# A change to a kernel

A Trainium2 kernel in Tile for eight cores. Each change is traced through the code before it is run; then its result is given, and at the end why.

## The inputs

From the reference program:

~~~python
kernel_name = 'mk_macaron_d1_jaxref_r8_930874'
~~~

The reference program's inputs, by name, type and shape, before any split over the cores:

~~~text
L0_attn_x: bfloat16 [32, 256, 128]
L0_attn_W_qkv: bfloat16 [128, 384]
L0_attn_W_out: bfloat16 [128, 128]
L0_ffn_router_w: bfloat16 [8, 128]
L0_ffn_w1: bfloat16 [128, 1536]
L0_ffn_w2: bfloat16 [1536, 128]
~~~

## The kernel

This version passes the check below.

~~~python
import numpy as np
import concourse.bass as bass
from concourse import mybir
F16 = mybir.dt.float16
BF = mybir.dt.bfloat16
F32 = mybir.dt.float32
ALU = mybir.AluOpType
AF = mybir.ActivationFunctionType
NB = 4
T = 256
WIDTHS = [128] * 4 + [256] * 4
CHUNK_EXPERT = [e for e in range(8) for _ in range(WIDTHS[e] // 128)]
NCH = len(CHUNK_EXPERT)
SUM_SCALE = 1.0 / T
H_SCALE = 0.5
Y_SCALE = 0.5 / H_SCALE ** 2
ORDER = """
    X0 W0 X0 W0 R10 RW W1 RW W2 W1 RW xT W2 H100 RW Y100 RW H102 xT H100 R10 W R10 W R10 H102 H100 H105 W H105 R10 R10
    setup R10 R10 H103 R10 setup H102 R10 H105 H101 R10 R11 H103 H101 R11 W R10 H103 R11 H104 H101 H113 R10 R11 H104
    T1000 R11 R11 T1010 R11 R11 R10 H113 R10 H104 H112 T1000 R10 H112 R11 R11 H110 R10 R11 R10 H110 R10 H114 H112 R10
    T1001 R10 R11 H114 R10 R11 H120 T1010 R11 R11 H123 D1011 H120 T1001 T1011 H123 D1000 R11 H114 H115 T1011 H125 H110
    R11 T1000 H115 T1010 T1001 R11 R11 T1011 H120 R11 H115 H111 F100 R11 W H125 W H111 AT0 Y110 H113 R11 AT0 H125 H122
    H111 AT0 H134 AT0 H122 T1110 AT0 D1101 H134 AT0 T1111 T1110 AT0 D1201 H133 H123 T1100 H134 T1111 H133 AT0 H121 AT0
    T1100 H124 T1101 H121 H122 H133 H124 T1100 H121 T1110 T1101 H132 H124 AT0 T1200 AT0 T1201 AT0 T1200 H132 T1101
    D1200 T1201 T1111 AT0 T1211 D1210 F110 AT0 T1210 AT0 AT0 T1211 H132 AT1 Y120 T1200 AT1 H130 AT0 T1210 AT1 H131 AT1
    AT0 D1300 AT0 H130 T1210 D1310 AT0 T1201 H130 AT1 T1211 H131 AT0 AT1 H135 F120 AT1 AT0 H131 AT2 Y130 H135 AT0 AT1
    AT2 T1300 AT0 T1310 H135 AT1 AT2 W AT0 W W AT2 T1300 AT0 W AT1 AT1 AT0 AT1 T1300 AT2 T1310 H203 H201 H203 R20 R20
    AT1 AT2 T1310 R20 H203 AT1 H204 H201 R20 T1311 AT1 AT1 H204 H200 AT2 H201 T1301 R20 R20 AT1 H200 H202 R20 T1311
    R20 AT1 AT1 H202 H200 H205 T1301 R20 AT2 W H205 AT1 T1301 R20 H202 T1311 H205 T2010 F130 R20 T2000 AT1 AT2 T2010
    AT1 H204 Y200 AT3 R20 AT2 W R20 AT1 W R20 W AT2 AT3 W W R20 AT1 AT2 AT3 R20 R20 T2011 AT3 AT1 AT3 R20 AT2 AT3 AT1
    R20 AT3 AT2 W W R20 W AT2 AT1 D2010 T2000 AT3 AT2 H212 D2001 T2011 H214 AT3 T2000 T2010 H212 AT2 AT3 R21 R21 AT3
    T2001 H214 AT3 R21 H215 H214 T2001 H213 H212 R21 AT2 AT3 AT2 H213 R21 T2001 R21 AT3 T2011 H215 R21 AT3 H213 R21 W
    AT2 W R21 AT3 H210 H211 F200 R21 H210 AT2 AT3 H215 Y210 AT2 R21 H211 R21 AT3 R21 AT3 AT2 W R21 F200 AT3 H210 AT2
    T2101 R21 T2111 AT2 T2101 R21 R21 H211 AT3 AT2 T2111 R21 AT3 R21 T2100 AT2 R21 T2110 AT3 D2110 T2100 H225 T2110
    H222 D2101 R22 H225 T2100 H222 T2110 D2111 AT3 T2101 H225 R22 R22 H224 H222 AT3 T2111 R22 H224 H223 R22 R22 AT3
    R22 H223 R22 H220 H224 AT3 R22 H220 F210 H221 R22 R23 Y220 H221 R22 R23 F210 H223 H220 H233 R22 R22 H232 H233 R22
    W R22 W H232 R22 H221 H233 H235 T2211 R23 R22 R22 H232 H235 H231 R22 R23 R22 T2211 T2201 R23 H235 D2210 H231 R23
    H230 R23 T2201 D2211 T2200 H230 R23 H234 T2200 H231 R23 T2210 H234 W H230 R23 T2200 T2210 R23 H234 R23 T2310 R23
    R23 T2311 R23 T2310 R23 T2210 R23 R23 T2311 T2201 R23 T2211 R23 T2300 T2310 D2311 F220 T2301 T2300 F220 Y231 T2310
    T2301 T2300 T2311 W W F231 D2301 W Y230 T2300 F231 T2301 F230 F230
""".split()
POOL_SQUARES = """
    H100 H102 H103 H104 H110 H112 H113 H120 H122 H132 H134 H135 H200 H201 H202 H203 H204 H210 H212 H213 H215 H221 H222
    H223 H224 H231
""".split()
ACT_HALVES = """
    T1000 T1011 T1101 T1200 T1201 T1210 T1300 T1310 T2001 T2010 T2101 T2110 T2111 T2210 T2211 T2301 T2311
""".split()
DVE_COPIES = """
    AT2.8 AT3.26 F120.0 F200.0 H100.1 H102.1 H103.1 H113.1 H115.1 H122.1 H125.1 H132.1 H135.1 H204.1 H211.1 H220.1
    H222.1 RW.1 RW.3 W0.1 W1.1 X0.1
""".split()
POOL_STEPS = """
    AT0.9 AT1.9 AT3.9 R10.18 R20.16 R21.16 R23.16
""".split()
SPLIT_KVQ = """
    AT0
""".split()
def input_shard_spec():
    return {"L0_attn_x": (("core_a", "core_b", "hbm"), None, None)}
def _const_f16():
    ident = np.eye(128, dtype=np.float32)
    inv = 1.0 / 500000.0 ** (np.arange(0, 8, 2, dtype=np.float32) / 8)
    t = 2 * np.arange(128)[:, None] + np.arange(2)[None, :]
    ang = t.astype(np.float32)[:, :, None] * inv[None, None, :]
    ang = np.tile(np.concatenate([ang, ang], -1), (1, 1, 16))
    cos, sin = np.cos(ang), np.sin(ang) * np.tile(np.repeat([-1.0, 1.0], 4), 16)
    sc = 8 ** -0.5
    cs = np.concatenate([cos * sc, cos, sin * sc, sin], -1).reshape(128, 1024)
    c = np.arange(128)
    blk = (c[:, None] // 8 == c[None, :] // 8) * SUM_SCALE
    return np.concatenate([ident, ident / Y_SCALE, cs, blk, blk, np.ones((128, 256))], 1).astype(np.float16)
def kernel(tc, ins, outs):
    nc = tc.nc
    x, out = ins["L0_attn_x"], outs[0]
    with (
        tc.sbuf_pool(name="const", bufs=1) as cp,
        tc.sbuf_pool(name="work", bufs=1) as wp,
        tc.sbuf_pool(name="keep", bufs=1) as kp,
        tc.psum_pool(name="ph", bufs=2) as ph,
        tc.psum_pool(name="pt", bufs=2) as pt,
        tc.psum_pool(name="pm", bufs=1) as pm,
    ):
        nc.scalar.preload_act_table_set("natural_log_exp_and_others")
        w1 = cp.tile([128, 1536], BF, name="w1")
        cb = cp.tile([128, 258], BF, name="cb")
        nc.vector.memset(cb[:, 128:256], 1.0)
        nothing = nc.gpsimd.to_reg(0.0)
        nc.gpsimd.affine_select(cb[:, 0:128], cb[:, 128:256], [[1, 128]], ALU.is_equal, nothing, base=0, channel_multiplier=-1)
        nc.vector.tensor_scalar(cb[:, 128:256], cb[:, 0:128], -1.0 / 128, None, ALU.add)
        nc.vector.memset(cb[:, 256:258], 1.0 / 128)
        identb, center, onesb = cb[:, 0:128], cb[:, 128:256], cb[:, 256:257]
        x_sb = kp.tile([128, NB, 2, 128], BF, name="x_sb")
        xv = x[:, :, :].rearrange("b (p n) d -> p b n d", n=2)
        nc.sync.dma_start(out=x_sb[:, 0:2], in_=xv[:, 0:2])
        nc.scalar.dma_start(out=w1[:, 0:512], in_=ins["L0_ffn_w1"][:, 0:512])
        nc.sync.dma_start(out=w1[:, 512:1536], in_=ins["L0_ffn_w1"][:, 512:1536])
        rw = cp.tile([8, 128], BF, name="rw")
        nc.sync.dma_start(out=rw[:], in_=ins["L0_ffn_router_w"][:, :])
        const = cp.tile([128, 1792], F16, name="const")
        cdram = nc.inline_tensor(_const_f16(), name="ctab")
        nc.sync.dma_start(out=const[:, 0:256], in_=cdram[:, 0:256])
        nc.sync.dma_start(out=x_sb[:, 2:4], in_=xv[:, 2:4])
        ident, identy = const[:, 0:128], const[:, 128:256]
        cs = const[:, 256:1280].rearrange("p (n c) -> p n c", n=2)
        kvmask = const[:, 1280:1792]
        w2 = cp.tile([128, NCH, 128], BF, name="w2")
        nc.sync.dma_start(out=w2[:], in_=ins["L0_ffn_w2"].rearrange("(c p) d -> p c d", p=128))
        wqkv = cp.tile([128, 384], BF, name="wqkv")
        nc.sync.dma_start(out=wqkv[:], in_=ins["L0_attn_W_qkv"][:, :])
        nc.sync.dma_start(out=const[:, 256:1792], in_=cdram[:, 256:1792])
        wout = cp.tile([128, 128], BF, name="wout")
        nc.sync.dma_start(out=wout[:], in_=ins["L0_attn_W_out"][:, :])
        eps = cp.tile([128, 1], F32, name="eps")
        nc.gpsimd.memset(eps[:], 1e-5)
        zero = cp.tile([128, 512], BF, name="zero")
        nc.vector.memset(zero[:], 0.0)
        ybank = pt.tile([128, 2, 128], F32, name="ybank", tag="y", bufs=1)
        for i in range(8):
            nc.tensor.matmul(ybank[:], lhsT=zero[:, 0:128], rhs=zero[:, 0:256], start=True, stop=True)
        xT0 = kp.tile([128, 2, 4, 128], F16, name="xT0")
        w1c = cp.tile([128, 1536], F16, name="w1c")
        def vector(task, step):
            return nc.gpsimd if f"{task}.{step}" in POOL_STEPS else nc.vector
        def evacuate(task, step, dst, src, scale=None):
            if f"{task}.{step}" not in DVE_COPIES:
                nc.scalar.activation(dst, src, AF.Copy, scale=1.0 if scale is None else scale)
            elif scale is None:
                nc.vector.tensor_copy(dst, src)
            else:
                nc.vector.tensor_scalar(dst, src, scale, None, ALU.mult)
        def transpose_x(grp):
            tp = pm.tile([128, 4, 128], BF, name=f"tp{grp}", tag="m0")
            for n in range(4):
                nc.tensor.transpose(tp[:, n], x_sb[:, 2 * grp + n // 2, n % 2], identb)
            yield
            evacuate(("X0", "xT")[grp], 1, xT0[:, grp], tp[:])
            yield
        def center_w1(k):
            wps = ph.tile([128, 512], F32, name=f"wps{k}", tag="h") if k < 2 else pt.tile([128, 512], F32, name=f"wps{k}", tag="ye")
            nc.tensor.matmul(wps[:], lhsT=center, rhs=w1[:, k * 512:(k + 1) * 512], start=True, stop=True)
            yield
            evacuate(f"W{k}", 1, w1c[:, k * 512:(k + 1) * 512], wps[:], H_SCALE)
            yield
        def router_weights():
            rt_ps = pm.tile([128, 8], F32, name="rt_ps", tag="m1")
            nc.tensor.matmul(rt_ps[:], lhsT=rw[:], rhs=identb[0:8, 0:8], start=True, stop=True)
            yield
            rt = wp.tile([128, 8], BF, name="rt")
            evacuate("RW", 1, rt[:], rt_ps[:])
            yield
            rtc = pm.tile([128, 8], F32, name="rtc", tag="m1")
            nc.tensor.matmul(rtc[:], lhsT=center, rhs=rt[:], start=True, stop=True)
            yield
            evacuate("RW", 3, rwt[:, 0], rtc[:])
            yield
            nc.vector.tensor_tensor(rwt[:, 1], rtc[:], rwt[:, 0], ALU.subtract)
            yield
        wall = cp.tile([128, 384], F16, name="wall")
        qkv = [kp.tile([128, 2, 512], F16, name=f"qkv{b}") for b in range(NB)]
        for b in range(NB):
            nc.gpsimd.memset(qkv[b][:, :, 384:512], 1.0)
        def setup_attn():
            wps = pm.tile([128, 384], F32, name="wqps", tag="m0")
            nc.tensor.matmul(wps[:], lhsT=center, rhs=wqkv[:], start=True, stop=True)
            yield
            nc.scalar.activation(wall[:], wps[:], AF.Copy)
            yield
        y_open = [ybank[:]]
        y_open.append(None)
        def keep_warm():
            while True:
                if y_open:
                    idle = len(y_open) == 2
                    nc.tensor.matmul(y_open[0], lhsT=zero[:, 0:128], rhs=zero[:, 0:y_open[0].shape[1] * 128], start=idle, stop=idle)
                yield
        def stream_tag(b):
            return f"m{b % 3}"
        def squares(xT, nt, xc, name):
            sq = wp.tile([128, nt, 128], BF, name=f"sq{name}")
            nc.scalar.activation(sq[:].rearrange("p n t -> p (n t)"), xc, AF.Square)
            return sq
        def stats(sq, nt, st, name):
            for i in range(nt):
                nc.tensor.matmul(st[:, i:i + 1], lhsT=sq[:, i], rhs=onesb, start=True, stop=True)
            yield
            lv = wp.tile([128, nt], F32, name=f"lv{name}")
            nc.scalar.activation(lv[:], st, AF.Ln, bias=eps[:])
            yield
            rs = wp.tile([128, nt], F32, name=f"rs{name}")
            nc.scalar.activation(rs[:], lv[:], AF.Exp, scale=-0.5)
            yield
            return lv, rs
        def router(xT, nt, c, name, tag=None):
            w = nt * 128
            if nt == 2:
                ps = pm.tile([128, w + 9 * nt], F32, name=f"xc{name}", tag=tag)
                xc, st, lg = ps[:, 0:w], ps[:, w:w + nt], ps[:, w + nt:]
            else:
                ps = pm.tile([128, w], F32, name=f"xc{name}", tag="m2")
                ps2 = pm.tile([128, 9 * nt], F32, name=f"lg{name}", tag="m1")
                xc, st, lg = ps[:], ps2[:, 0:nt], ps2[:, nt:]
            lg = lg.rearrange("p (n e) -> p n e", e=8)
            nc.tensor.matmul(xc, lhsT=center, rhs=xT.rearrange("p n t -> p (n t)"), start=True, stop=True)
            yield
            for i in range(nt):
                nc.tensor.matmul(lg[:, i], lhsT=xT[:, i], rhs=rwt[:, 0], start=True, stop=False)
                nc.tensor.matmul(lg[:, i], lhsT=xT[:, i], rhs=rwt[:, 1], start=False, stop=True)
            yield
            sq = squares(xT, nt, xc, name)
            yield
            z = wp.tile([128, nt, 16], F32, name=f"z{name}")
            nc.vector.tensor_copy(z[:, :, 0:8], lg)
            yield
            for i in range(nt):
                nc.vector.max(z[:, i, 8:16], z[:, i, 0:8])
                yield
            mask = wp.tile([128, nt, 8], F32, name=f"mask{name}")
            nc.vector.tensor_tensor(mask[:], z[:, :, 0:8], z[:, :, 9:10].to_broadcast([128, nt, 8]), ALU.is_ge)
            yield
            lv, rs = yield from stats(sq, nt, st, name)
            p = wp.tile([128, nt, 10], F32, name=f"p{name}")
            nc.vector.tensor_tensor(p[:], z[:, :, 0:10], rs[:, :, None].to_broadcast([128, nt, 10]), ALU.mult)
            yield
            nc.scalar.activation(p[:], p[:], AF.Exp, scale=-1.0)
            yield
            nc.scalar.activation(rs[:], lv[:], AF.Exp, scale=-1.0)
            yield
            nc.vector.tensor_scalar(p[:], p[:], 1e30, 1.0, ALU.min, ALU.add)
            yield
            nc.vector.reciprocal(p[:], p[:])
            yield
            den = wp.tile([128, nt], F32, name=f"den{name}")
            nc.vector.scalar_tensor_tensor(den[:], p[:, :, 8], 1e-20, p[:, :, 9], ALU.add, ALU.add)
            yield
            vector(f"R{1 if nt == 4 else 2}{name[1]}", 18 if nt == 4 else 16).tensor_tensor(mask[:], p[:, :, 0:8], mask[:], ALU.mult)
            yield
            nc.vector.reciprocal(den[:], den[:])
            yield
            nc.vector.tensor_tensor(den[:], den[:], rs[:], ALU.mult)
            yield
            nc.vector.tensor_tensor(c, mask[:], den[:, :, None].to_broadcast([128, nt, 8]), ALU.mult)
            yield
        def hidden(xT, g, k, pool, tag):
            h = ph.tile([128, 2, T], F32, name=f"h{tag}{k}", tag="h")
            for i in range(2):
                c = 2 * k + i
                nc.tensor.matmul(h[:, i], lhsT=w1c[:, c * 128:(c + 1) * 128], rhs=xT.rearrange("p n t -> p (n t)"), start=True, stop=True)
            yield
            r = wp.tile([128, 2, T], F16, name=f"r{tag}{k}", tag=f"r_{tag[1]}", bufs=6)
            if f"H{tag}{k}.1" in DVE_COPIES:
                nc.vector.tensor_scalar(r[:], h[:], 0.0, None, ALU.max)
            else:
                nc.scalar.activation(r[:], h[:], AF.Relu)
            yield
            eng = nc.gpsimd if pool else nc.vector
            eng.tensor_tensor(g[:, 2 * k:2 * k + 2], r[:], r[:], ALU.mult)
            yield
        def diagonals(c, t, half, dg, name):
            dg.append(wp.tile([128, 4, 128], F16, name="dg" + name))
            nc.gpsimd.affine_select(dg[0][:], c[:, t, half * 4:half * 4 + 4, None].to_broadcast([128, 4, 128]),
                                    [[0, 4], [1, 128]], ALU.is_equal, nothing, base=0, channel_multiplier=-1)
            yield
        def combine_half(y, g, c, t, half, final, dg, late, ffn, tag):
            cc = c[:, t, half * 4:half * 4 + 4]
            ye = pt.tile([128, 4, 128], F32, name=f"ye{tag}{t}{half}", tag="ye")
            for k in ((0, 1, 2, 3) if half == 0 else range(4, NCH)):
                e = CHUNK_EXPERT[k]
                nc.tensor.matmul(ye[:, e % 4], lhsT=g[:, k, t * 128:(t + 1) * 128], rhs=w2[:, k],
                                 start=(k == 0 or CHUNK_EXPERT[k - 1] != e), stop=(k == NCH - 1 or CHUNK_EXPERT[k + 1] != e))
            yield
            pe = wp.tile([128, 4, 128], F16, name=f"pe{tag}{t}{half}", tag=f"pe_{tag[1]}", bufs=4)
            if late or dg is not None:
                evacuate(f"T{tag}{t}{half}", 1, pe[:], ye[:])
            else:
                nc.vector.tensor_tensor(pe[:], ye[:], cc[:, :, None].to_broadcast([128, 4, 128]), ALU.mult)
            yield
            if late and dg is None:
                for e in range(4):
                    nc.vector.tensor_scalar(pe[:, e], pe[:, e], cc[:, e:e + 1], None, ALU.mult)
                yield
            for e in range(4):
                diag = dg[0][:, e] if dg is not None else ident
                lhsT, rhs = (pe[:, e], diag) if ffn == 1 else (diag, pe[:, e])
                nc.tensor.matmul(y[0][:, t], lhsT=lhsT, rhs=rhs, start=False, stop=(final and e == 3))
            if final:
                y_open.clear()
            yield
        def attn(xT, x2, name):
            tag = stream_tag(int(name))
            ps = pm.tile([128, 258], F32, name=f"xcb{name}", tag=tag)
            nc.tensor.matmul(ps[:, 0:256], lhsT=center, rhs=xT.rearrange("p n t -> p (n t)"), start=True, stop=True)
            yield
            sq = squares(xT, 2, ps[:, 0:256], f"b{name}")
            yield
            _, rs = yield from stats(sq, 2, ps[:, 256:258], f"b{name}")
            qv = qkv[int(name)]
            for n in range(2):
                qkps = pm.tile([128, 384], F32, name=f"qkps{name}{n}", tag=tag)
                nc.tensor.matmul(qkps[:], lhsT=xT[:, n], rhs=wall[:], start=True, stop=True)
                yield
                evacuate(f"AT{name}", 6 + 2 * n, qv[:, n, 0:384], qkps[:], rs[:, n:n + 1])
                yield
            qk = wp.tile([128, 2, 256], F16, name=f"qk{name}", tag=f"qk_{name}", bufs=1)
            rot = wp.tile([128, 2, 256], F16, name=f"rot{name}", tag=f"rot_{name}", bufs=1)
            vector(f"AT{name}", 9).tensor_tensor(qk[:], qv[:, :, 0:256], cs[:, :, 0:256], ALU.mult)
            yield
            src, sn, dst = (a.rearrange("p n (h s j) -> p n h s j", s=2, j=4) for a in (qv[:, :, 0:256], cs[:, :, 256:512], rot[:]))
            for i in range(2):
                nc.vector.tensor_tensor(dst[:, :, :, i], src[:, :, :, 1 - i], sn[:, :, :, i], ALU.mult)
                yield
            vector(f"AT{name}", 12).tensor_tensor(qk[:], qk[:], rot[:], ALU.add)
            yield
            ex = wp.tile([128, 2, 256], F16, name=f"ex{name}", tag=f"ex_{name}", bufs=1)
            nc.vector.tensor_scalar(ex[:], qk[:], 0.0, None, ALU.min)
            yield
            nc.vector.tensor_scalar(qk[:], qk[:], 0.0, None, ALU.max)
            yield
            nc.scalar.activation(ex[:], ex[:], AF.Exp)
            yield
            f = wp.tile([128, 2, 256], F16, name=f"f{name}", tag=f"f_{name}", bufs=1)
            vector(f"AT{name}", 16).tensor_tensor(f[:], qk[:], ex[:], ALU.add)
            yield
            kq = pm.tile([128, 512], F32, name=f"kq{name}", tag=tag)
            kv, qtp = kq[:, 0:256], kq[:, 256:512].rearrange("p (n t) -> p n t", n=2)
            for n in range(2):
                nc.tensor.matmul(qtp[:, n], lhsT=f[:, n, 0:128], rhs=ident, start=True, stop=True)
            yield
            for n in range(2):
                nc.tensor.matmul(kv, lhsT=f[:, n, 128:256], rhs=qv[:, n, 256:512], start=(n == 0), stop=(n == 1))
            yield
            kvq = wp.tile([128, 512], F16, name=f"kvq{name}", tag=f"kvq_{name}", bufs=1)
            kvm, qt = kvq[:, 0:256], kvq[:, 256:512]
            if f"AT{name}" in SPLIT_KVQ:
                nc.scalar.activation(qt, kq[:, 256:512], AF.Copy)
                yield
                nc.vector.tensor_tensor(kvm, kv, kvmask[:, 0:256], ALU.mult)
                yield
            else:
                nc.vector.tensor_tensor(kvq[:], kq[:], kvmask, ALU.mult)
                yield
                yield
            nd = pm.tile([128, 2, 256], F32, name=f"nd{name}", tag=tag)
            nc.tensor.matmul(nd[:, 1], lhsT=kvm[:, 128:256], rhs=qt[:], start=True, stop=True)
            nc.tensor.matmul(nd[:, 0], lhsT=kvm[:, 0:128], rhs=qt[:], start=True, stop=True)
            yield
            rec = wp.tile([128, 256], F32, name=f"rec{name}", tag=f"rec_{name}", bufs=1)
            nc.scalar.activation(rec[:], nd[:, 1], AF.Ln)
            yield
            nc.scalar.activation(rec[:], rec[:], AF.Exp, scale=-1.0)
            yield
            ot = wp.tile([128, 256], F16, name=f"ot{name}", tag=f"ot_{name}", bufs=1)
            nc.vector.scalar_tensor_tensor(ot[:], rec[:], 1e6 / SUM_SCALE, nd[:, 0], ALU.min, ALU.mult)
            yield
            ap = pm.tile([128, 2, 128], F32, name=f"ap{name}", tag=tag)
            nc.tensor.matmul(ap[:], lhsT=ident, rhs=xT, start=True, stop=False)
            nc.tensor.matmul(ap[:], lhsT=wout[:], rhs=ot[:], start=False, stop=True)
            yield
            evacuate(f"AT{name}", 26, x2, ap[:])
            yield
        def start1(y, xT, b):
            y.append(ybank)
            nc.tensor.matmul(y[0][:], lhsT=identy, rhs=xT, start=True, stop=False)
            y_open[:] = [y[0][:]]
            yield
        def end1(y, x1, b):
            y_open[:] = [ybank[:], None]
            evacuate(f"F1{b}0", 0, x1, y[0][:], Y_SCALE)
            yield
        PARTS = {b: ((0,), (1,)) if b == NB - 1 else ((0, 1),) for b in range(NB)}
        every = [kp.tile([128, 8, 2, 128], BF, name=f"every{b}") for b in range(NB)]
        recv = {}
        sent = [0] * NB
        def start2(y, x2, b, part):
            y.append(ybank)
            for t in part:
                nc.tensor.matmul(y[0][:, t], lhsT=x2[:, t], rhs=identy, start=(t == part[0]), stop=False)
            y_open[:] = [y[0][:, part[0]:part[-1] + 1]]
            yield
        def end2(y, b, part, cc):
            n0, n = part[0], len(part)
            y_open[:] = [ybank[:], None]
            mine = kp.tile([128, n, 128], BF, name=f"mine{b}{n0}")
            evacuate(f"F2{b}{n0}", 0, mine[:], y[0][:, n0:n0 + n], Y_SCALE)
            yield
            dst = every[b][:, :, n0:n0 + n].rearrange("p r n d -> p r (n d)")
            cc.remote_dma_broadcast_einops(dst, mine[:].rearrange("p n d -> p (n d)"), remote_sem=recv[b, n0], repeat="R p f -> S p R f")
            cc.wait_inc(recv[b, n0], 16, acquire=[dst])
            sent[b] += 1
            if sent[b] == len(PARTS[b]):
                nc.sync.dma_start(out=out.rearrange("(r b) (p n) d -> b p r n d", b=NB, n=2)[b], in_=every[b][:])
            yield
        def tiles(name):
            return [kp.tile([128, 2, 128], F16, name=f"{name}{b}") for b in range(NB)]
        x1, x2 = tiles("x1_"), tiles("x2_")
        g1 = [kp.tile([128, NCH, T], F16, name=f"g1_{b}") for b in range(NB)]
        g2 = g1
        c1 = [kp.tile([128, 4, 8], F16, name=f"c1_{g}") for g in range(2)]
        c2 = [kp.tile([128, 2, 8], F32 if b == 3 else F16, name=f"c2_{b}") for b in range(NB)]
        def x0(b):
            return xT0[:, b // 2, 2 * (b % 2):2 * (b % 2) + 2]
        diags = {}
        rwt = cp.tile([128, 2, 8], F16, name="rwt")
        tasks = {
            "X0": transpose_x(0), "xT": transpose_x(1), "RW": router_weights(), **{f"W{k}": center_w1(k) for k in range(3)},
            "setup": setup_attn(),
            "R10": router(xT0[:, 0], 4, c1[0][:], "a0"), "R11": router(xT0[:, 1], 4, c1[1][:], "a1"),
        }
        sends = [(b, p[0]) for b in range(NB) for p in PARTS[b]]
        engines = {mybir.EngineType.PE, mybir.EngineType.Pool, mybir.EngineType.Activation, mybir.EngineType.DVE}
        with (
            tc.collective(replica_groups=[list(range(8))], shared_outs=[e[:] for e in every], sems=len(sends)) as cc,
            tc.manual_schedule(engines=engines),
        ):
            recv.update(zip(sends, cc.sems))
            for b in range(NB):
                tasks[f"AT{b}"] = attn(x1[b][:], x2[b][:], f"{b}")
                tasks[f"R2{b}"] = router(x2[b][:], 2, c2[b][:], f"c{b}", stream_tag(b))
                for ffn, xT, g in ((1, x0(b), g1[b]), (2, x2[b][:], g2[b])):
                    for k in range(6):
                        t = f"H{ffn}{b}{k}"
                        tasks[t] = hidden(xT, g, k, t in POOL_SQUARES, f"{ffn}{b}")
                    c = c1[b // 2][:, 2 * (b % 2):2 * (b % 2) + 2] if ffn == 1 else c2[b][:]
                    for part in ((0, 1),) if ffn == 1 else PARTS[b]:
                        y, p = [], f"{ffn}{b}{part[0]}"
                        tasks["Y" + p] = start1(y, xT, b) if ffn == 1 else start2(y, xT, b, part)
                        tasks["F" + p] = end1(y, x1[b][:], b) if ffn == 1 else end2(y, b, part, cc)
                        for half in range(2):
                            for n in part:
                                t = f"T{ffn}{b}{n}{half}"
                                if t in ACT_HALVES:
                                    diags[t] = []
                                    tasks["D" + t[1:]] = diagonals(c, n, half, diags[t], t)
                                tasks[t] = combine_half(y, g, c, n, half, half == 1 and n == part[-1], diags.get(t),
                                                        ffn == 2 and b == NB - 1, ffn, f"{ffn}{b}")
            tasks["W"] = keep_warm()
            for t in ORDER:
                next(tasks[t])
~~~

## The check

Each version is built for the chip and then run in the instruction-level simulator with its race detector on. The run must end, and the outputs must be finite and agree with the reference within bounds. A version can fail by a data race, a semaphore race, a deadlock, NaN or inf, wrong values, a read of memory that it has not written, or a refusal by the build. The simulator fills memory that was never written with NaN and refuses most reads of bytes that still belong to an earlier tile. Tile gives a tile its slot at its first write; tiles of one tag take their slots in the order in which the code first writes them, while other ready work may be reordered; a deadlock over slots is found when the kernel is built.

## Change 1, to the kernel above

~~~diff
--- before.py
+++ after.py
@@ -172,17 +172,19 @@
             while True:
                 if y_open:
                     idle = len(y_open) == 2
-                    nc.tensor.matmul(y_open[0], lhsT=zero[:, 0:128], rhs=zero[:, 0:y_open[0].shape[1] * 128], start=idle, stop=idle)
+                    nc.tensor.matmul(y_open[0], lhsT=zero[:, 0:y_open[0].shape[0]], rhs=zero[:, 0:256], start=idle, stop=idle)
                 yield
         def stream_tag(b):
             return f"m{b % 3}"
+        def columns(a, t, by_half):
+            return a.rearrange("d n (h q) -> d h n q", h=2)[:, t] if by_half else a[:, t]
         def squares(xT, nt, xc, name):
             sq = wp.tile([128, nt, 128], BF, name=f"sq{name}")
             nc.scalar.activation(sq[:].rearrange("p n t -> p (n t)"), xc, AF.Square)
             return sq
-        def stats(sq, nt, st, name):
+        def stats(sq, nt, st, name, by_half=False):
             for i in range(nt):
-                nc.tensor.matmul(st[:, i:i + 1], lhsT=sq[:, i], rhs=onesb, start=True, stop=True)
+                nc.tensor.matmul(st[:, i:i + 1], lhsT=columns(sq[:], i, by_half), rhs=onesb, start=True, stop=True)
             yield
             lv = wp.tile([128, nt], F32, name=f"lv{name}")
             nc.scalar.activation(lv[:], st, AF.Ln, bias=eps[:])
@@ -191,7 +193,7 @@
             nc.scalar.activation(rs[:], lv[:], AF.Exp, scale=-0.5)
             yield
             return lv, rs
-        def router(xT, nt, c, name, tag=None):
+        def router(xT, nt, c, name, tag=None, by_half=False):
             w = nt * 128
             if nt == 2:
                 ps = pm.tile([128, w + 9 * nt], F32, name=f"xc{name}", tag=tag)
@@ -204,8 +206,8 @@
             nc.tensor.matmul(xc, lhsT=center, rhs=xT.rearrange("p n t -> p (n t)"), start=True, stop=True)
             yield
             for i in range(nt):
-                nc.tensor.matmul(lg[:, i], lhsT=xT[:, i], rhs=rwt[:, 0], start=True, stop=False)
-                nc.tensor.matmul(lg[:, i], lhsT=xT[:, i], rhs=rwt[:, 1], start=False, stop=True)
+                nc.tensor.matmul(lg[:, i], lhsT=columns(xT, i, by_half), rhs=rwt[:, 0], start=True, stop=False)
+                nc.tensor.matmul(lg[:, i], lhsT=columns(xT, i, by_half), rhs=rwt[:, 1], start=False, stop=True)
             yield
             sq = squares(xT, nt, xc, name)
             yield
@@ -218,7 +220,7 @@
             mask = wp.tile([128, nt, 8], F32, name=f"mask{name}")
             nc.vector.tensor_tensor(mask[:], z[:, :, 0:8], z[:, :, 9:10].to_broadcast([128, nt, 8]), ALU.is_ge)
             yield
-            lv, rs = yield from stats(sq, nt, st, name)
+            lv, rs = yield from stats(sq, nt, st, name, by_half)
             p = wp.tile([128, nt, 10], F32, name=f"p{name}")
             nc.vector.tensor_tensor(p[:], z[:, :, 0:10], rs[:, :, None].to_broadcast([128, nt, 10]), ALU.mult)
             yield
@@ -266,7 +268,7 @@
             ye = pt.tile([128, 4, 128], F32, name=f"ye{tag}{t}{half}", tag="ye")
             for k in ((0, 1, 2, 3) if half == 0 else range(4, NCH)):
                 e = CHUNK_EXPERT[k]
-                nc.tensor.matmul(ye[:, e % 4], lhsT=g[:, k, t * 128:(t + 1) * 128], rhs=w2[:, k],
+                nc.tensor.matmul(ye[:, e % 4], lhsT=columns(g[:, k].rearrange("p (n t) -> p n t", n=2), t, late), rhs=w2[:, k],
                                  start=(k == 0 or CHUNK_EXPERT[k - 1] != e), stop=(k == NCH - 1 or CHUNK_EXPERT[k + 1] != e))
             yield
             pe = wp.tile([128, 4, 128], F16, name=f"pe{tag}{t}{half}", tag=f"pe_{tag[1]}", bufs=4)
@@ -281,8 +283,12 @@
                 yield
             for e in range(4):
                 diag = dg[0][:, e] if dg is not None else ident
-                lhsT, rhs = (pe[:, e], diag) if ffn == 1 else (diag, pe[:, e])
-                nc.tensor.matmul(y[0][:, t], lhsT=lhsT, rhs=rhs, start=False, stop=(final and e == 3))
+                if late:
+                    for n in range(2):
+                        nc.tensor.matmul(y[0][:, n], lhsT=diag[:, n * 64:n * 64 + 64], rhs=pe[:, e], start=False, stop=(final and e == 3 and n == 1))
+                else:
+                    lhsT, rhs = (pe[:, e], diag) if ffn == 1 else (diag, pe[:, e])
+                    nc.tensor.matmul(y[0][:, t], lhsT=lhsT, rhs=rhs, start=False, stop=(final and e == 3))
             if final:
                 y_open.clear()
             yield
@@ -367,28 +373,28 @@
             y_open[:] = [ybank[:], None]
             evacuate(f"F1{b}0", 0, x1, y[0][:], Y_SCALE)
             yield
-        PARTS = {b: ((0,), (1,)) if b == NB - 1 else ((0, 1),) for b in range(NB)}
-        every = [kp.tile([128, 8, 2, 128], BF, name=f"every{b}") for b in range(NB)]
+        PARTS = {b: (0, 1) if b == NB - 1 else (0,) for b in range(NB)}
+        every = {(b, p): kp.tile([128 // len(PARTS[b]), 8, 256], BF, name=f"every{b}{p}") for b in range(NB) for p in PARTS[b]}
         recv = {}
-        sent = [0] * NB
         def start2(y, x2, b, part):
-            y.append(ybank)
-            for t in part:
-                nc.tensor.matmul(y[0][:, t], lhsT=x2[:, t], rhs=identy, start=(t == part[0]), stop=False)
-            y_open[:] = [y[0][:, part[0]:part[-1] + 1]]
+            late = b == NB - 1
+            y.append(ybank[0:64] if late else ybank)
+            for n in range(2):
+                x = x2[:, n, 64 * part:64 * part + 64] if late else x2[:, n]
+                nc.tensor.matmul(y[0][:, n], lhsT=x, rhs=identy, start=(n == 0), stop=False)
+            y_open[:] = [y[0][:]]
             yield
         def end2(y, b, part, cc):
-            n0, n = part[0], len(part)
             y_open[:] = [ybank[:], None]
-            mine = kp.tile([128, n, 128], BF, name=f"mine{b}{n0}")
-            evacuate(f"F2{b}{n0}", 0, mine[:], y[0][:, n0:n0 + n], Y_SCALE)
-            yield
-            dst = every[b][:, :, n0:n0 + n].rearrange("p r n d -> p r (n d)")
-            cc.remote_dma_broadcast_einops(dst, mine[:].rearrange("p n d -> p (n d)"), remote_sem=recv[b, n0], repeat="R p f -> S p R f")
-            cc.wait_inc(recv[b, n0], 16, acquire=[dst])
-            sent[b] += 1
-            if sent[b] == len(PARTS[b]):
-                nc.sync.dma_start(out=out.rearrange("(r b) (p n) d -> b p r n d", b=NB, n=2)[b], in_=every[b][:])
+            rows = every[b, part].shape[0]
+            mine = kp.tile([rows, 2, 128], BF, name=f"mine{b}{part}")
+            evacuate(f"F2{b}{part}", 0, mine[:], y[0][:], Y_SCALE)
+            yield
+            dst = every[b, part][:]
+            cc.remote_dma_broadcast_einops(dst, mine[:].rearrange("p n d -> p (n d)"), remote_sem=recv[b, part], repeat="R p f -> S p R f")
+            cc.wait_inc(recv[b, part], 16, acquire=[dst])
+            ov = out.rearrange("(r b) (p n) d -> b p r (n d)", b=NB, n=2)[b]
+            nc.sync.dma_start(out=ov[rows * part:rows * (part + 1)], in_=dst)
             yield
         def tiles(name):
             return [kp.tile([128, 2, 128], F16, name=f"{name}{b}") for b in range(NB)]
@@ -406,32 +412,33 @@
             "setup": setup_attn(),
             "R10": router(xT0[:, 0], 4, c1[0][:], "a0"), "R11": router(xT0[:, 1], 4, c1[1][:], "a1"),
         }
-        sends = [(b, p[0]) for b in range(NB) for p in PARTS[b]]
+        sends = list(every)
         engines = {mybir.EngineType.PE, mybir.EngineType.Pool, mybir.EngineType.Activation, mybir.EngineType.DVE}
         with (
-            tc.collective(replica_groups=[list(range(8))], shared_outs=[e[:] for e in every], sems=len(sends)) as cc,
+            tc.collective(replica_groups=[list(range(8))], shared_outs=[e[:] for e in every.values()], sems=len(sends)) as cc,
             tc.manual_schedule(engines=engines),
         ):
             recv.update(zip(sends, cc.sems))
             for b in range(NB):
                 tasks[f"AT{b}"] = attn(x1[b][:], x2[b][:], f"{b}")
-                tasks[f"R2{b}"] = router(x2[b][:], 2, c2[b][:], f"c{b}", stream_tag(b))
+                tasks[f"R2{b}"] = router(x2[b][:], 2, c2[b][:], f"c{b}", stream_tag(b), b == NB - 1)
                 for ffn, xT, g in ((1, x0(b), g1[b]), (2, x2[b][:], g2[b])):
                     for k in range(6):
                         t = f"H{ffn}{b}{k}"
                         tasks[t] = hidden(xT, g, k, t in POOL_SQUARES, f"{ffn}{b}")
                     c = c1[b // 2][:, 2 * (b % 2):2 * (b % 2) + 2] if ffn == 1 else c2[b][:]
-                    for part in ((0, 1),) if ffn == 1 else PARTS[b]:
-                        y, p = [], f"{ffn}{b}{part[0]}"
+                    for part in (0,) if ffn == 1 else PARTS[b]:
+                        late = ffn == 2 and b == NB - 1
+                        y, p = [], f"{ffn}{b}{part}"
                         tasks["Y" + p] = start1(y, xT, b) if ffn == 1 else start2(y, xT, b, part)
                         tasks["F" + p] = end1(y, x1[b][:], b) if ffn == 1 else end2(y, b, part, cc)
                         for half in range(2):
-                            for n in part:
+                            for n in (part,) if late else range(2):
                                 t = f"T{ffn}{b}{n}{half}"
                                 if t in ACT_HALVES:
                                     diags[t] = []
                                     tasks["D" + t[1:]] = diagonals(c, n, half, diags[t], t)
-                                tasks[t] = combine_half(y, g, c, n, half, half == 1 and n == part[-1], diags.get(t),
+                                tasks[t] = combine_half(y, g, c, n, half, half == 1 and (late or n == 1), diags.get(t),
                                                         ffn == 2 and b == NB - 1, ffn, f"{ffn}{b}")
             tasks["W"] = keep_warm()
             for t in ORDER:
~~~

### Trace

1. The diff, hunk by hunk.
 - `keep_warm`: `lhsT` becomes `zero[:, 0:y_open[0].shape[0]]` and `rhs` a fixed 256 columns; it writes `ybank`.
 - New `columns`; `stats` and `router` gain `by_half`. Touches `lhsT` views of `sq` and `xT`.
 - `combine_half`: `lhsT` view of `g` through `columns`; for `late`, two 64-column matmuls per expert into `y[0][:, n]`.
 - `PARTS`, `every`, `start2`, `end2`: batch 3 is split by partition halves instead of by `n`. `every` becomes five tiles, two of them `[64, 8, 256]`; `mine` becomes `[rows, 2, 128]`; there is one output DMA per part.
 - Task table: `sends = list(every)`, five `shared_outs`, `part` now an integer, new `n` ranges and `final`.

2. `keep_warm`. At the start `y_open` is `[ybank[:], None]`, so `shape[0]` is 128 and the matmul is [128 x 128] by [128 x 256], as before. After a late `start2`, `y_open[0]` is `ybank[0:64]`: stationary 64 columns, output `[64, 2, 128]`, 256 columns, 1 KiB of one bank. `idle` is False, so it adds zeros. Do those columns hold a started group? `start2` runs both `n` before setting `y_open[:] = [y[0][:]]`, so yes. After `y_open.clear()` the guard `if y_open` skips the matmul.

3. `columns` with `by_half`. Input `[128, 2, 128]`, rearranged `"d n (h q) -> d h n q"` to `[128, 2, 2, 64]`, then `[:, t]` gives `[128, 2, 64]` with element steps 128 and 1. For `t = 1` the columns start at 64 and 192. Output row m is n*64+q, standing for position 64t+q of `x2[:, n]`. Dim 0 still steps one partition; later dims stay within the row (at most 255 of 256). Is a stationary operand with two free dims legal? The Trainium skill gives operands as a start address plus up to four step/count pairs (SBUF page), and partitions come from dim 0 only, which holds here. The printed kernel has only two-dimensional `lhsT`; the builder's own shape test is not printed. This stays a residual risk.

4. Router for batch 3. `xc` and `sq` are still in (n, t) order, `[128, 2, 128]`. `st[:, i:i + 1]` comes from `columns(sq[:], i, True)` and `lg[:, i]` from `columns(xT, i, True)`, so statistics and logits share row order n*64+q for half i. `z`, `mask`, `rs`, `p`, `den` and `c` are all per row and per i. `c2[3][m, i, e]` therefore belongs to half i. Does any caller of `R23` lack the flag? `router(x2[b][:], 2, c2[b][:], f"c{b}", stream_tag(b), b == NB - 1)` supplies it. `R10` and `R11`, with `nt` 4, default to False, so `columns` returns `a[:, t]`.

5. `attn` also calls `stats` without the flag, and its `rs[:, n:n + 1]` scales `qkps` built from `xT[:, n]`. Unchanged, consistent.

6. `combine_half`, expert part. `g[:, k]` is `[128, 256]`, stored by `hidden` in (n t) order; the rearrangement with `n=2` recovers `[128, 2, 128]`. `late` is passed as `ffn == 2 and b == NB - 1`, the same condition that sets `by_half`, so rows of `ye` match rows of `c2[3][:, t]`. For FFN1 of batch 3, `late` is False and the plain view is used; `x1` and `attn` keep their layout.

7. `combine_half`, accumulation. With a diagonal, `dg[0][m, e, col]` is c at m == col. `diag[:, n * 64:n * 64 + 64]` as `lhsT` gives out[q, d] = c[n*64+q] * pe[n*64+q, d], written to `ybank[0:64, n]`. Without one, `pe` was multiplied by `cc` and `ident` selects the same rows. Shapes: `lhsT` [128, 64], `rhs` [128, 128], output [64, 128]; all F16. `start2` puts 2*x2 or its scaled form from `x2[:, n, 64 * part:64 * part + 64]` at the same place: row q, column n. The residual and the experts meet on the same token.

8. PSUM bits. In the late `start2`, n=0 has `start=True`. By the Trainium skill's PSUM page this clears the whole bank on quadrants 0 and 1; n=1 without start then finds clear bits and overwrites. Later matmuls find bits set over all 256 columns on partitions 0-63 and add. Could an old idle W on partitions 64-127 matter? Nobody reads those rows in the late phase. `stop` falls only on n=1, and the page says it has no effect.

9. Order of the tail: `F220 Y231 T2310 T2301 T2300 T2311 W W F231 D2301 W Y230 T2300 F231 T2301 F230 F230`. The late task without a diagonal has four steps: ye, evacuate, multiply, accumulate. `T2310` appears four times, the fourth after `Y231`. `T2311` (in `ACT_HALVES`) has three, the third after `Y231`, with `D2311` already run. `T2300`'s fourth and `T2301`'s third come after `Y230`, with `D2301` earlier. Both parts share `ybank[0:64]`: does part 0 overwrite part 1 before it is read? The first step of `F231` evacuates before W and `Y230`, and Tile orders those writes after that read of the same tile. The second step of `F231` only sends `mine`.

10. `final`: `half == 1 and (late or n == 1)`. For `T2311` and `T2301` True, each being the last accumulation of its part. Batches 0-2 and FFN1 use n == 1 as before. Task names `Y230`, `Y231`, `F230`, `F231`, and `F1b0` are all formed, since `part` prints as 0 or 1; nothing in `ORDER` is missing.

11. `end2`. For b=3, `rows` is 64; `mine` `[64, 2, 128]` is fully written from `y[0][:]` `[64, 2, 128]`. `dst` is `[64, 8, 256]`, source `[64, 256]`, matching `"R p f -> S p R f"`. Each part has its own tile and its own semaphore: `sends` is (0,0), (1,0), (2,0), (3,0), (3,1), five semaphores as before. The wait of 16 is once per semaphore. Does 64 rows change the increments? The DMA page splits by a divisor of the outer size up to 16, 64 divides by 16, and the count to full is 16 for any k; how the broadcast counts remote senders is not printed.

12. Output. `ov` is `[128, 8, 256]`: `(n d)` merges contiguous elements. Rows `64*part` to `64*part+64` for batch 3, 0 to 128 for the rest. Row p = 64*part+q, column block n is token 2p+n, as `xv` loaded it. The two DMAs cover disjoint DRAM rows, and each reads its tile after `acquire=[dst]`. The removed `sent` gate only held back one combined store, so no wait is orphaned.

13. Space. Growth is one 4096-byte `every` tile and about 512 bytes of `mine`. The larger holdings (`g1` 24 KiB, the `r` tiles 24 KiB, attention work about 26 KiB, diagonals 17 KiB, `every` 20 KiB, the `pe` tiles 16 KiB) leave the total below 208 KiB. PSUM allocation is unchanged.

14. Weighing. Row order agrees from router through expert outputs, diagonals, residual, broadcast and store; the shared bank is evacuated before reuse; task counts match. The riskiest new access is the two-dimensional stationary view in `columns`, legal by the operand form described in step 3, followed by the 64-partition shared outputs, whose shapes close in step 11. No fault is met in the printed lines; the forecast is a pass, with a builder refusal of the view or of unequal shared outputs as the main alternative.

Verdict before the run: it passes the check (chance of passing: 80 in 100).

### Result

The version was refused by the build.

~~~text
AssertionError: matmul: the stationary operand (lhsT) lowers to [[256, 128], [128, 2], [1, 64]], which must be a [K, M] pattern with exactly one free dimension (got 3 dims including the partition dim); slice or rearrange lhsT so its free dims merge (the compiler back end: "RHS AP can only have one free dimension")
~~~

## Trying a fix

The build reads the stationary operand as 128 partitions stepping 256, then free dims [128, 2] and [1, 64]; only one free dim is allowed. `columns(a, t, True)` makes them: it takes 64 columns from each `n`, and the two runs start 128 apart, so they cannot merge. Step 14 of the trace held this view legal. The row of 256 fits `sq[:]`, `xT` and `g[:, k]`, so the router logits, `stats` and the late experts share the slip. A repair can make each half's 128 columns contiguous. Every reader of batch 3's `x2` is in FFN2 (`R23`, `H23k`, `start2`), so its one writer, the last evacuation of `attn`, can store (half, n, q) order. Then `sq` and `g` inherit it, plain slices suffice, and `start2` takes `x2[:, part, 64 * n:64 * n + 64]`.

~~~diff
--- before.py
+++ after.py
@@ -177,13 +177,11 @@
         def stream_tag(b):
             return f"m{b % 3}"
-        def columns(a, t, by_half):
-            return a.rearrange("d n (h q) -> d h n q", h=2)[:, t] if by_half else a[:, t]
         def squares(xT, nt, xc, name):
             sq = wp.tile([128, nt, 128], BF, name=f"sq{name}")
             nc.scalar.activation(sq[:].rearrange("p n t -> p (n t)"), xc, AF.Square)
             return sq
-        def stats(sq, nt, st, name, by_half=False):
+        def stats(sq, nt, st, name):
             for i in range(nt):
-                nc.tensor.matmul(st[:, i:i + 1], lhsT=columns(sq[:], i, by_half), rhs=onesb, start=True, stop=True)
+                nc.tensor.matmul(st[:, i:i + 1], lhsT=sq[:, i], rhs=onesb, start=True, stop=True)
             yield
             lv = wp.tile([128, nt], F32, name=f"lv{name}")
@@ -194,5 +192,5 @@
             yield
             return lv, rs
-        def router(xT, nt, c, name, tag=None, by_half=False):
+        def router(xT, nt, c, name, tag=None):
             w = nt * 128
             if nt == 2:
@@ -207,6 +205,6 @@
             yield
             for i in range(nt):
-                nc.tensor.matmul(lg[:, i], lhsT=columns(xT, i, by_half), rhs=rwt[:, 0], start=True, stop=False)
-                nc.tensor.matmul(lg[:, i], lhsT=columns(xT, i, by_half), rhs=rwt[:, 1], start=False, stop=True)
+                nc.tensor.matmul(lg[:, i], lhsT=xT[:, i], rhs=rwt[:, 0], start=True, stop=False)
+                nc.tensor.matmul(lg[:, i], lhsT=xT[:, i], rhs=rwt[:, 1], start=False, stop=True)
             yield
             sq = squares(xT, nt, xc, name)
@@ -221,5 +219,5 @@
             nc.vector.tensor_tensor(mask[:], z[:, :, 0:8], z[:, :, 9:10].to_broadcast([128, nt, 8]), ALU.is_ge)
             yield
-            lv, rs = yield from stats(sq, nt, st, name, by_half)
+            lv, rs = yield from stats(sq, nt, st, name)
             p = wp.tile([128, nt, 10], F32, name=f"p{name}")
             nc.vector.tensor_tensor(p[:], z[:, :, 0:10], rs[:, :, None].to_broadcast([128, nt, 10]), ALU.mult)
@@ -269,5 +267,5 @@
             for k in ((0, 1, 2, 3) if half == 0 else range(4, NCH)):
                 e = CHUNK_EXPERT[k]
-                nc.tensor.matmul(ye[:, e % 4], lhsT=columns(g[:, k].rearrange("p (n t) -> p n t", n=2), t, late), rhs=w2[:, k],
+                nc.tensor.matmul(ye[:, e % 4], lhsT=g[:, k, t * 128:(t + 1) * 128], rhs=w2[:, k],
                                  start=(k == 0 or CHUNK_EXPERT[k - 1] != e), stop=(k == NCH - 1 or CHUNK_EXPERT[k + 1] != e))
             yield
@@ -363,5 +361,8 @@
             nc.tensor.matmul(ap[:], lhsT=wout[:], rhs=ot[:], start=False, stop=True)
             yield
-            evacuate(f"AT{name}", 26, x2, ap[:])
+            if int(name) == NB - 1:
+                evacuate(f"AT{name}", 26, x2.rearrange("d h (n q) -> d n h q", n=2), ap[:].rearrange("d n (h q) -> d n h q", h=2))
+            else:
+                evacuate(f"AT{name}", 26, x2, ap[:])
             yield
         def start1(y, xT, b):
@@ -381,5 +382,5 @@
             y.append(ybank[0:64] if late else ybank)
             for n in range(2):
-                x = x2[:, n, 64 * part:64 * part + 64] if late else x2[:, n]
+                x = x2[:, part, 64 * n:64 * n + 64] if late else x2[:, n]
                 nc.tensor.matmul(y[0][:, n], lhsT=x, rhs=identy, start=(n == 0), stop=False)
             y_open[:] = [y[0][:]]
@@ -422,5 +423,5 @@
             for b in range(NB):
                 tasks[f"AT{b}"] = attn(x1[b][:], x2[b][:], f"{b}")
-                tasks[f"R2{b}"] = router(x2[b][:], 2, c2[b][:], f"c{b}", stream_tag(b), b == NB - 1)
+                tasks[f"R2{b}"] = router(x2[b][:], 2, c2[b][:], f"c{b}", stream_tag(b))
                 for ffn, xT, g in ((1, x0(b), g1[b]), (2, x2[b][:], g2[b])):
                     for k in range(6):
~~~

Each stationary operand now has one contiguous free run of 64 or 128 columns. Row n*64+q of half `part` means the same token in the statistics, logits, experts, diagonals and residual. The new risk is `AT3.26`, a copy with three free dims whose two sides step differently; its counts 2, 2 and 64 agree. The 64-partition shared outputs and the late sums in `ybank[0:64]` were hidden by the refusal and could still fail. No space or step count changes, so a pass is likely. Chance of passing: 85 in 100.

The patched version passed the check.

The pass confirms that plain slices build and that the five-part split, with `AT3.26` writing the half order, gives right values; the patched version was not run on a chip. The patch cures the fault for the check and gives up no part of the change. No other printed `lhsT` needs mending. One point is false: "The row of 256 fits" `g[:, k]`, whose row is 12 * 256 = 3072 elements.

## Why change 1 failed

The rule that decides the case is in the message: a stationary operand is a [K, M] pattern with exactly one free dimension. Before the change every `lhsT` met it, because `sq[:, i]`, `xT[:, i]` and `g[:, k, t * 128:(t + 1) * 128]` are each one run of 128 columns. The refused operand is likely the one in the router's `lg` matmuls, which `R23` issues before `stats`.

On a chip. The build refuses this version, so no program exists and nothing reaches a chip.

The trace in hindsight. Step 3 met the fault and did not follow it. It derived the two-dimensional pattern correctly, asked whether a stationary operand may have it, and leaned on the SBUF page's start address and step/count pairs. That general operand form does not say that a matmul's `lhsT` may have two free dims. Step 14 then called the view "legal by the operand form described in step 3", although step 3 had left it a residual risk.

The printed code gave a warning: every other `lhsT`, such as `diag[:, n * 64:n * 64 + 64]` and `w1c[:, c * 128:(c + 1) * 128]`, is a single run.

Step 7 also misstates the residual: `Y_SCALE` is 0.5 / 0.25 = 2 and `identy` is `ident / Y_SCALE`, so `start2` adds `x2` / 2, not twice `x2`. Its "all F16" holds for the operands only, since the output `ybank` is F32. The row-order argument is unaffected. Step 9 says that the second step of `F231` "only sends `mine`"; that step also calls `cc.wait_inc` and issues the output DMA, but none of these touches `ybank`, so its conclusion stands.

To carry over. When a change passes a rearranged view as a matmul's `lhsT`, lower it to step/count pairs and check that its free dims merge into one. If they do not, the operand must be sliced or laid out differently; one way is to put the permutation into the write that produces the tile, as the patched version does.
